# A change to a kernel

A Trainium2 kernel in raw Bass. Each change is traced through the code before it is run; then its result is given, and at the end why.

## The inputs

The reference program's inputs, by name, type and shape:

~~~text
x: float32 [64, 768]
src: int32 [2048]
dst: int32 [2048]
edge_attr_256: float32 [2048, 256]
edge_attr_32: float32 [2048, 32]
node_type_6: int32 [64]
L0_gnn_Wn: float32 [768, 768]
L0_gnn_bn: float32 [768]
L0_gnn_We: float32 [768, 256]
L0_gnn_be: float32 [768]
L0_gnn_W1: float32 [3, 768, 1536]
L0_gnn_b1: float32 [3, 768]
L0_gnn_ln_g: float32 [3, 768]
L0_gnn_ln_b: float32 [3, 768]
L0_gnn_W2: float32 [3, 768, 768]
L0_gnn_b2: float32 [3, 768]
L0_gnn_Wqkv: float32 [2304, 768]
L0_gnn_bqkv: float32 [2304]
L0_gnn_Wo: float32 [768, 768]
L0_gnn_bo: float32 [768]
L0_ffn_slots: float32 [64, 768]
L0_ffn_scale: float32 [64]
L0_ffn_fc1_weight: float32 [64, 768, 48]
L0_ffn_fc1_bias: float32 [64, 48]
L0_ffn_fc2_weight: float32 [64, 48, 768]
L0_ffn_fc2_bias: float32 [64, 768]
L0_ffn_norm_weight: float32 [768]
L1_gnn_W_type: float32 [6, 768, 768]
L1_gnn_b_type: float32 [6, 768]
L1_gnn_msg_W1: float32 [1536, 768]
L1_gnn_msg_b1: float32 [768]
L1_gnn_msg_W2: float32 [768, 768]
L1_gnn_msg_b2: float32 [768]
L1_gnn_edge_W1: float32 [32, 192]
L1_gnn_edge_b1: float32 [192]
L1_gnn_edge_W2: float32 [192, 1]
L1_gnn_edge_b2: float32 [1]
L1_gnn_agg_W1: float32 [768, 768]
L1_gnn_agg_b1: float32 [768]
L1_gnn_agg_W2: float32 [768, 768]
L1_gnn_agg_b2: float32 [768]
L1_gnn_out_W: float32 [768, 768]
L1_gnn_out_b: float32 [768]
L1_gnn_ln_g: float32 [768]
L1_gnn_ln_b: float32 [768]
L1_ffn_enc_w: float32 [768, 64]
L1_ffn_enc_b: float32 [64]
L1_ffn_sw_w: float32 [64, 8]
L1_ffn_sw_b: float32 [8]
L1_ffn_w1: float32 [8, 768, 64]
L1_ffn_b1: float32 [8, 64]
L1_ffn_w2: float32 [8, 64, 768]
L1_ffn_b2: float32 [8, 768]
~~~

## The kernel

This version passes the check below. Parts that the changes do not touch are left out, as marked.

~~~python
import concourse.bass as bass
from concourse import mybir
from contextlib import ExitStack
N = 64
E = 2048
D = 768
HALF = D // 2
P = 128
NI = D // P
NJ = NI // 2
L = 3
DE = 256
DA = 32
H4 = D // 4
HEADS = 8
DH = D // HEADS
HJ = HEADS // 2
F = 48
TYPES = 6
R = 64
X = 8
TE = E // P
NB = N * F // D
SB = N // 32
Q = D // 4
SLOT = 3 * D
RING = 13
EPS = 1e-5
ROW_BE, ROW_BN, ROW_B1, ROW_B2, ROW_BQKV, ROW_BO, ROW_FC1 = 0, 1, 2, 5, 8, 11, 12
ROW_TYPE, ROW_MSG1, ROW_AGG1, ROW_AGG2, ROW_OUT, ROW_FFN1, ROW_EDGE1 = 16, 22, 23, 24, 25, 26, 27
ROW_NORM, ROW_LNG, ROW_LNB, ROW_EDGE2 = 28, 29, 30, 31
ROW_MSG2, ROW_FFN2, ROW_FC2 = 32, 33, 64
C_G, C_B, C_ENCB, C_SCALE = 0, L * NI, 2 * L * NI, 2 * L * NI + 1
COL_PACK = 2 * L * NI + 2
def chunk(i):
    return 3 * (i % 2) + i // 2
def load_order():
    order = [("ef", 0), ("ef", 1), ("We", 0), ("Wn", 0), ("Wn", 1)]
    for l in range(L):
        order += [(f"W1a{l}", 0), (f"W1a{l}", 1), (f"W1b{l}", 0), (f"W1b{l}", 1), (f"W2{l}", 0), (f"W2{l}", 1)]
    order += [(f"W{c}", k) for c in "qkvo" for k in range(2)]
    order += [(f"fc1{b}", k) for b in range(NB) for k in range(2)]
    order += [(f"fc2{b}", k) for b in range(NB) for k in range(2)]
    order += [(f"Wt{t}", k) for t in range(TYPES) for k in range(2)]
    order += [("Wma", 0), ("Wmb", 0), ("Wma", 1), ("Wmb", 1)]
    order += [(w, k) for w in ("Wm2", "Wg1", "Wg2", "Wout", "w1", "w2") for k in range(2)]
    return order
def part_width(name):
    return {"ef": TE // 2 * DE, "We": 2 * D, "w1": 3 * X * R, "w2": 2 * D}.get(name, SLOT)
LOADS = load_order()
LOAD = {part: k for k, part in enumerate(LOADS)}
COMBINES = ["x0", "slots", "l0", "l1", "l2", "f0", "tok", "g1", "go", "f1"]
POWERS = ["x0", "slots", "l0", "l1", "l2", "f0", "tok", "g1", "go", "f1"]
TURNS = ["x0", "edges", "slots", "l0", "l1", "l2", "nodes", "attn", "tok", "xn1", "h", "msg", "agg1", "agg2", "h2", "x3"]
GATES = [2, 4, 6, 8]
CONSTS = ["ident", "mix", "iota", "blocks", "small", "pair", "fills", "slotmask", "probs"]
def build(nc, ins, out):
    fp32, bf16, i32, f32r = mybir.dt.float32, mybir.dt.bfloat16, mybir.dt.int32, mybir.dt.float32r
    ALU, ACT, AX = mybir.AluOpType, mybir.ActivationFunctionType, mybir.AxisListType
    ctx = ExitStack()
    with ctx:
        def sb(name, shape, dt=fp32):
            return ctx.enter_context(nc.sbuf_tensor(name, shape, dt))
        def bank(name):
            return ctx.enter_context(nc.psum_tensor(name, [P, 512], fp32))
        def sem(name):
            return ctx.enter_context(nc.semaphore(name))
        ring = sb("ring", [P, RING, SLOT])
        bias = sb("bias", [P, D])
# ... lines 70 to 72 left out
        x0 = sb("x0", [P, HALF])
        x1 = sb("x1", [P, HALF])
        x2 = sb("x2", [P, HALF])
        x3 = sb("x3", [P, HALF])
        nodes = sb("nodes", [P, HALF])
        row = sb("row", [P, HALF])
        keep = sb("keep", [P, HALF])
        hrow = sb("hrow", [P, HALF])
        tmp = sb("tmp", [P, HALF])
        cols = sb("cols", [P, NI, N])
        slots = sb("slots", [P, HALF])
        slots_t = sb("slots_t", [P, NI, N])
        edges2 = sb("edges2", [P, NJ, 4, N])
        comb = sb("comb", [P, NJ, 4, N])
# ... lines 87 to 99 left out
        pair = sb("pair", [P, E], f32r)
        pq = sb("pq", [P, 2, D], f32r)
# ... lines 102 to 105 left out
        gatesel = sb("gatesel", [P, N])
        routesel = sb("routesel", [P, N])
        ident = sb("ident", [P, P])
# ... lines 109 to 111 left out
        eps3 = sb("eps3", [P, 3])
        nhalf = sb("nhalf", [P, 1])
        slotmask = sb("slotmask", [P, NJ, P], bf16)
        scratch = sb("scratch", [P, 1])
        stat6 = sb("stat6", [P, 6])
        mv = sb("mv", [P, len(COMBINES), 2])
        sc = sb("sc", [P, len(COMBINES), 4])
        pin = sb("pin", [P, len(POWERS)])
        pout = sb("pout", [P, len(POWERS)])
# ... lines 121 to 147 left out
        msg = big[:, 0:3 * D].rearrange("p (k c) -> p k c", k=3)
# ... lines 149 to 158 left out
        pr = sb("pr", [P, X])
        cand = sb("cand", [P, X])
        route = sb("route", [P, X])
        route_pad = sb("route_pad", [N, P])
        T = [bank(f"T{k}") for k in range(3)]
        ACC = [bank(f"ACC{k}") for k in range(4)]
        SM = bank("SM")
        arrived = [sem(f"arrived{k}") for k in range(RING)]
        ring_used = sem("ring_used")
        x_in, idx_in, type_in, bias_in, col_in, tail_in = (sem(n) for n in ("x_in", "idx_in", "type_in", "bias_in", "col_in", "tail_in"))
        ew1_clear = sem("ew1_clear")
# ... lines 170 to 173 left out
        dve_link, act_link = sem("dve_link"), sem("act_link")
        stats_ready, combined, power_asked, power_done = sem("stats_ready"), sem("combined"), sem("power_asked"), sem("power_done")
        rows_ready, turned_a, turned_b, cols_a, cols_b = sem("rows_ready"), sem("turned_a"), sem("turned_b"), sem("cols_a"), sem("cols_b")
# ... lines 177 to 184 left out
        logits_made, logits_max, soft_made, soft_ready, soft_turned = sem("logits_made"), sem("logits_max"), sem("soft_made"), sem("soft_ready"), sem("soft_turned")
        weights_act, weights_dve, mixed_made, mixed_a, mixed_b = sem("weights_act"), sem("weights_dve"), sem("mixed_made"), sem("mixed_a"), sem("mixed_b")
        hid_made, hid_turned, hid_masked, y_ready, mix_out = sem("hid_made"), sem("hid_turned"), sem("hid_masked"), sem("y_ready"), sem("mix_out")
        typed_ready, typesel_ready, pq_dve = sem("typed_ready"), sem("typesel_ready"), sem("pq_dve")
        pair_turned, pq_round = sem("pair_turned"), sem("pq_round")
        pair_ready, gathered, msg_act, msg_dve, scattered = sem("pair_ready"), sem("gathered"), sem("msg_act"), sem("msg_dve"), sem("scattered")
        enc_made, enc_ready, route_made, route_max, route_exp = sem("enc_made"), sem("enc_ready"), sem("route_made"), sem("route_max"), sem("route_exp")
        route_ready, route_turned, routesel_ready = sem("route_ready"), sem("route_turned"), sem("routesel_ready")
        gelu_made, exp_turned, exp_cols, final_ready = sem("gelu_made"), sem("exp_turned"), sem("exp_cols"), sem("final_ready")
        def used(name, part=1):
            return LOAD[name, part] + 1
        def slot(name, part):
            k = LOAD[name, part]
            return ring[:, k % RING, 0:part_width(name)]
        def at(names, name):
            return names.index(name) + 1
        def halves(ap, n=HALF):
            return [(h, ap[h * N:(h + 1) * N, 0:n]) for h in range(2)]
        block = ctx.enter_context(nc.Block())
        @block.sync
        def _(sp):
            sp.dma_start(x0[:, :], ins["x"]).then_inc(x_in, 16)
            for k, (name, part) in enumerate(LOADS):
                if k >= RING:
                    sp.wait_ge(ring_used, k - RING + 1)
                src = ins[name]
                w = part_width(name)
                sp.dma_start(slot(name, part), src[:, part * w:(part + 1) * w]).then_inc(arrived[k % RING], 16)
            sp.wait_ge(final_ready, 1)
            sp.dma_start(out, row[:, :]).then_inc(out_done, 16)
            sp.wait_ge(out_done, 16)
# ... lines 216 to 218 left out
            def link(op):
                links[0] += 1
                op.then_inc(pool_link, 1)
                pool.wait_ge(pool_link, links[0])
            made = [0]
            def done(op):
                made[0] += 1
                op.then_inc(consts_made, 1)
                pool.wait_ge(consts_made, made[0])
            def diagonal(ap, base, pattern, fill):
                return nc.gpsimd.affine_select(out=ap, in_=ap, pattern=pattern, compare_op=ALU.not_equal, fill=fill,
                                               base=base, channel_multiplier=1)
# ... lines 231 to 245 left out
            def power(name):
                k = POWERS.index(name)
                pool.wait_ge(power_asked, k + 1)
                nc.gpsimd.tensor_tensor(pout[:, k:k + 1], pin[:, k:k + 1], nhalf[:, :], ALU.pow).then_inc(power_done, 1)
# ... lines 250 to 270 left out
            def gate_products(first, last):
                for u in range(first, last):
                    pool.wait_ge(gate_relu, u + 1)
                    if u >= 2:
                        pool.wait_ge(gate_red, u - 1)
                    nc.gpsimd.tensor_tensor(eprod[:, u % 2, :], ehid[:, u % 2, :], rows4[:, 3, :], ALU.mult).then_inc(gate_mult, 1)
# ... lines 277 to 286 left out
        def _(pe):
            def mm(o, lhsT, rhs, start=True, stop=True):
                return nc.tensor.matmul(o, lhsT, rhs, start=start, stop=stop)
            def ready(name, part):
                k = LOAD[name, part]
                pe.wait_ge(arrived[k % RING], 16 * (k // RING + 1))
            def combine(name, sums=False):
                k = COMBINES.index(name)
                pe.wait_ge(stats_ready, k + 1)
                last = mm(SM[:, 0:2], mean2[:, :], mv[:, k, :])
                if not sums:
                    last = mm(SM[:, 2:3], diff2[:, :], mv[:, k, 0:1])
                last.then_inc(combined, 1)
            def turn(name, src):
                pe.wait_ge(rows_ready, at(TURNS, name))
                for j in range(NJ):
                    o = T[j // 2][:, (j % 2) * P:(j % 2 + 1) * P]
                    last = nc.tensor.transpose(o, src[:, j * P:(j + 1) * P], ident[:, :])
                    if j == 1:
                        last.then_inc(turned_a, 1)
                last.then_inc(turned_b, 1)
            def pick(k, n=N):
                return ident[:, k:k + 1].to_broadcast([P, n])
            def add_bias(acc, k, stat=None, width=HALF, end=False):
                for h in range(2):
                    last = mm(acc[h * N:(h + 1) * N, 0:width], pick(k) if stat is None else stat,
                              bias[:, h * width:(h + 1) * width], True, end)
                return last
            def product(acc, stationary, name, turn_name=None, first=False, end=True, width=HALF, per=3, n=NI):
                for i in range(n):
                    if turn_name and i == 0:
                        pe.wait_ge(cols_a, at(TURNS, turn_name))
                    if turn_name and i == 4:
                        pe.wait_ge(cols_b, at(TURNS, turn_name))
                    if i % per == 0:
                        ready(name, i // per)
                    w = slot(name, i // per).rearrange("p (i c) -> p i c", i=per)
                    for h in range(2):
                        last = mm(acc[h * N:(h + 1) * N, 0:width], stationary(i),
                                  w[:, i % per, h * width:(h + 1) * width], first and i == 0, end and i == n - 1)
                    if i % per == per - 1:
                        last.then_inc(ring_used, 1)
            def chunks(t):
                return lambda i: t[:, i, :]
# ... lines 331 to 383 left out
            def gate_hidden(first, last):
                for u in range(first, last):
                    acc = ACC[2 + u % 2]
                    if u >= 2:
                        pe.wait_ge(gate_relu, u - 1)
                    mm(acc[:, 0:2 * H4], pick(ROW_EDGE1, P), bias[:, 0:2 * H4], True, False)
                    mm(acc[:, 0:2 * H4], ea[:, u // 2, :], ew1[:, (u % 2) * 2 * H4:(u % 2 + 1) * 2 * H4], False, True)\
                        .then_inc(gate_made, 1)
# ... lines 392 to 487 left out
            def turn_hidden(k):
                pe.wait_ge(hid_made, 2 * k + 2)
                for j in range(NJ):
                    last = nc.tensor.transpose(T[1 + k][:, j * P:(j + 1) * P], hid[:, k, j * P:(j + 1) * P], ident[:, :])
                last.then_inc(hid_turned, 1)
# ... lines 493 to 520 left out
            last.then_inc(mix_out, 1)
            pe.wait_ge(typesel_ready, 1)
            add_bias(ACC[0], None, typesel[:, :])
            combine("g1")
            turn("xn1", keep)
            for t in range(TYPES):
                pe.wait_ge(typed_ready, t + 1)
                product(ACC[0], lambda i: typed[:, t, i, :], f"Wt{t}", end=t == TYPES - 1)
            for f in range(2):
                mm(ACC[1 + f][N:P, 0:HALF], pick(ROW_MSG1), bias[:, f * HALF:(f + 1) * HALF], True, False)
            turn("h", hrow)
            pe.wait_ge(cols_a, at(TURNS, "h"))
            pe.wait_ge(cols_b, at(TURNS, "h"))
            for i in range(NI):
                if i % 3 == 0:
                    ready("Wma", i // 3)
                    ready("Wmb", i // 3)
                wa = slot("Wma", i // 3).rearrange("p (i c) -> p i c", i=3)
                wb = slot("Wmb", i // 3).rearrange("p (i c) -> p i c", i=3)
                for f in range(2):
                    cs = slice(f * HALF, (f + 1) * HALF)
                    last_a = mm(ACC[1 + f][0:N, 0:HALF], cols[:, i, :], wa[:, i % 3, cs], i == 0, i == NI - 1)
                    last_b = mm(ACC[1 + f][N:P, 0:HALF], cols[:, i, :], wb[:, i % 3, cs], False, i == NI - 1)
                if i % 3 == 2:
                    last_a.then_inc(ring_used, 1)
                    last_b.then_inc(ring_used, 1)
            banks = [(T[0], T[1]), (T[2], SM), (ACC[3], ACC[1])]
            def gather(t):
                if t >= 3:
                    pe.wait_ge(msg_act, t - 2)
                    pe.wait_ge(msg_dve, t - 2)
                for f in range(2):
                    for k in range(2):
                        last = mm(banks[t % 3][f][:, 0:HALF], pair[:, t * P:(t + 1) * P],
                                  pq[:, k, f * HALF:(f + 1) * HALF], k == 0, k == 1)
                last.then_inc(gathered, 1)
            def scatter(t):
                pe.wait_ge(msg_act, t + 1)
                pe.wait_ge(msg_dve, t + 1)
                for h in range(2):
                    last = mm(ACC[0][h * N:(h + 1) * N, 0:HALF], to_dst[:, t, :], msg[:, t % 3, h * HALF:(h + 1) * HALF],
                              t == 0, t == TE - 1)
                last.then_inc(scattered, 1)
            pe.wait_ge(pq_dve, 1)
            gather(0)
            gather(1)
            for t in range(TE):
                if t + 2 < TE:
                    gather(t + 2)
                scatter(t)
            pe.wait_ge(gsum_ready, 1)
            add_bias(ACC[1], None, gatesel[:, :])
            turn("msg", row)
            product(ACC[1], chunks(cols), "Wm2", "msg")
            add_bias(ACC[2], ROW_AGG1)
            turn("agg1", row)
            product(ACC[2], chunks(cols), "Wg1", "agg1")
            add_bias(ACC[1], ROW_AGG2)
            turn("agg2", row)
            product(ACC[1], chunks(cols), "Wg2", "agg2")
            add_bias(ACC[2], ROW_OUT)
            turn("h2", row)
            product(ACC[2], chunks(cols), "Wout", "h2")
            add_bias(ACC[0], ROW_FFN1, width=4 * R)
            combine("go")
            combine("f1")
            turn("x3", row)
            pe.wait_ge(encw_in, 16)
            pe.wait_ge(cols_a, at(TURNS, "x3"))
            pe.wait_ge(cols_b, at(TURNS, "x3"))
            for i in range(NI):
                last = mm(ACC[3][0:R, 0:N], encw[:, i, :], cols[:, i, :], i == 0, i == NI - 1)
# ... lines 593 to 596 left out
            product(ACC[0], chunks(cols), "w1", width=4 * R)
            pe.wait_ge(route_ready, 1)
            nc.tensor.transpose(ACC[3][:, 0:N], route_pad[:, :], ident[0:N, 0:N]).then_inc(route_turned, 1)
            pe.wait_ge(gelu_made, 1)
            for j in range(2):
                last = nc.tensor.transpose(T[0][:, j * P:(j + 1) * P], tmp[:, j * P:(j + 1) * P], ident[:, :])
            last.then_inc(exp_turned, 1)
            pe.wait_ge(routesel_ready, 1)
            add_bias(ACC[1], None, routesel[:, :])
            pe.wait_ge(exp_cols, 1)
            product(ACC[1], chunks(cols), "w2", per=2, n=4)
        @block.vector
        def _(dve):
            v = nc.vector
            links = [0]
            def link(op):
                links[0] += 1
                op.then_inc(dve_link, 1)
                dve.wait_ge(dve_link, links[0])
            def statistics(name, src, eps):
                k = COMBINES.index(name)
                link(v.bn_stats(stat6[:, :], src))
                v.bn_aggr(mv[:, k, :], stat6[:, :]).then_inc(stats_ready, 1)
                dve.wait_ge(combined, k + 1)
                if eps is None:
                    link(v.tensor_copy(sc[:, k, 0:3], SM[:, 0:3]))
                else:
                    link(v.tensor_tensor(sc[:, k, 0:3], SM[:, 0:3], eps[:, :], ALU.add))
            def moments(name, src):
                k = COMBINES.index(name)
                statistics(name, src, eps3)
                q = POWERS.index(name)
                v.scalar_tensor_tensor(out=pin[:, q:q + 1], in0=sc[:, k, 2:3], scalar=sc[:, k, 2:3], in1=sc[:, k, 1:2],
                                       op0=ALU.mult, op1=ALU.add).then_inc(power_asked, 1)
            def root(name):
                q = POWERS.index(name)
                dve.wait_ge(power_done, q + 1)
                return pout[:, q:q + 1]
            def normalise(dst, name, src):
                r = root(name)
                k = COMBINES.index(name)
                return v.tensor_scalar(dst, src, sc[:, k, 0:1], r, ALU.subtract, ALU.mult)
            def collect(name, dst=None):
                dve.wait_ge(turned_a, at(TURNS, name))
                v.tensor_copy(cols[:, 0:4, :] if dst is None else dst, T[0][:, 0:4 * N]).then_inc(cols_a, 1)
            def sums_root(name, src, squares, least):
                k, q = COMBINES.index(name), POWERS.index(name)
                link(v.tensor_tensor_reduce(out=squares, in0=src, in1=src, scale=1.0, scalar=0.0, op0=ALU.mult,
                                            op1=ALU.add, accum_out=mv[:, k, 0:1]))
                v.tensor_copy(mv[:, k, 1:2], mv[:, k, 0:1]).then_inc(stats_ready, 1)
                dve.wait_ge(combined, k + 1)
                v.tensor_scalar(pin[:, q:q + 1], SM[:, 0:1], 2.0, least, ALU.mult, ALU.max).then_inc(power_asked, 1)
# ... lines 649 to 657 left out
            def onehot(o, c0):
                return v.tensor_tensor(o, idxf[:, c0:c0 + TE].unsqueeze(2).to_broadcast([P, TE, N]),
                                       irow[:, :].unsqueeze(1).to_broadcast([P, TE, N]), ALU.is_equal)
# ... lines 661 to 769 left out
            v.tensor_scalar(row[:, :], tmp[:, :], root("tok"), None, ALU.mult).then_inc(rows_ready, 1)
# ... lines 771 to 796 left out
            moments("g1", x2[:, :])
            normalise(keep[:, :], "g1", x2[:, :]).then_inc(rows_ready, 1)
            collect("xn1")
            dve.wait_ge(cols_a, at(TURNS, "xn1"))
            dve.wait_ge(cols_b, at(TURNS, "xn1"))
            for t in range(TYPES):
                v.tensor_tensor(typed[:, t, :, :], cols[:, :, :], typemask[:, t, :].unsqueeze(1).to_broadcast([P, NI, N]),
                                ALU.mult).then_inc(typed_ready, 1)
            dve.wait_ge(ring_used, used(f"Wt{TYPES - 1}"))
            v.tensor_copy(hrow[:, :], ACC[0][:, 0:HALF]).then_inc(rows_ready, 1)
            collect("h")
            dve.wait_ge(rows_kept, 4)
            link(v.tensor_tensor(x2[:, :], x2[:, :], rows4[:, 2, :], ALU.add))
            dve.wait_ge(ring_used, used("Wmb"))
            link(v.tensor_copy(pq[:, 0, HALF:D], ACC[2][:, 0:HALF]))
            v.tensor_tensor(pq[:, 1, HALF:D], ACC[2][:, 0:HALF], pq[:, 0, HALF:D].bitcast(fp32), ALU.subtract)
            dve.wait_ge(pq_round, 1)
            v.tensor_tensor(pq[:, 1, 0:HALF], ACC[1][:, 0:HALF], pq[:, 0, 0:HALF].bitcast(fp32), ALU.subtract)\
                .then_inc(pq_dve, 1)
            second = [T[1], SM, ACC[1]]
            for t in range(TE):
                dve.wait_ge(gathered, t + 1)
                if t >= 3:
                    dve.wait_ge(scattered, t - 2)
                v.tensor_scalar(msg[:, t % 3, HALF:D], second[t % 3][:, 0:HALF], gate[:, t:t + 1], 0.0, ALU.mult, ALU.max)\
                    .then_inc(msg_dve, 1)
            dve.wait_ge(scattered, TE)
            v.tensor_copy(row[:, :], ACC[0][:, 0:HALF]).then_inc(rows_ready, 1)
            collect("msg")
            dve.wait_ge(ring_used, used("Wm2"))
            v.tensor_copy(row[:, :], ACC[1][:, 0:HALF]).then_inc(rows_ready, 1)
            collect("agg1")
            dve.wait_ge(ring_used, used("Wg1"))
            v.tensor_scalar(row[:, :], ACC[2][:, 0:HALF], 0.0, None, ALU.max).then_inc(rows_ready, 1)
            collect("agg2")
            dve.wait_ge(ring_used, used("Wg2"))
            v.tensor_tensor(row[:, :], ACC[1][:, 0:HALF], hrow[:, :], ALU.add).then_inc(rows_ready, 1)
            collect("h2")
            dve.wait_ge(ring_used, used("Wout"))
            link(v.tensor_tensor(tmp[:, :], ACC[2][:, 0:HALF], keep[:, :], ALU.add))
            moments("go", tmp[:, :])
            ko = COMBINES.index("go")
            link(v.scalar_tensor_tensor(out=hrow[:, :], in0=tmp[:, :], scalar=sc[:, ko, 0:1], in1=rows4[:, 1, :],
                                        op0=ALU.subtract, op1=ALU.mult))
            link(v.scalar_tensor_tensor(out=x3[:, :], in0=hrow[:, :], scalar=root("go"), in1=x2[:, :],
                                        op0=ALU.mult, op1=ALU.add))
            moments("f1", x3[:, :])
            normalise(row[:, :], "f1", x3[:, :]).then_inc(rows_ready, 1)
            collect("x3")
            dve.wait_ge(enc_made, 1)
            v.tensor_scalar(enc_t[:, :, :], ACC[3][0:R, 0:N].unsqueeze(1).to_broadcast([R, 2, N]),
                            colp[0:R, C_ENCB:C_ENCB + 1], None, ALU.add).then_inc(enc_ready, 1)
            dve.wait_ge(route_made, 1)
            link(v.tensor_tensor(lg[:, :], T[2][:, 0:X], tail[:, 0:X], ALU.add))
            v.tensor_reduce(small[:, 4:5], lg[:, :], AX.X, ALU.max, negate=True).then_inc(route_max, 1)
            dve.wait_ge(route_exp, 1)
            link(v.reciprocal(small[:, 6:7], small[:, 5:6]))
# ... lines 854 to 857 left out
            link(v.tensor_reduce(mx[:, 0:1], cand[:, :], AX.X, ALU.max))
            link(v.tensor_scalar(route[:, :], cand[:, :], mx[:, 0:1], small[:, 7:8], ALU.is_equal, ALU.mult))
            v.tensor_copy(route_pad[:, ROW_FFN2:ROW_FFN2 + X], route[0:N, :]).then_inc(route_ready, 1)
            dve.wait_ge(act_link, 1)
            for h in range(2):
                rows = slice(h * N, (h + 1) * N)
                last = v.tensor_tensor(tmp[rows, 0:4 * R].rearrange("p (e r) -> p e r", e=4),
                                       hrow[rows, 0:4 * R].rearrange("p (e r) -> p e r", e=4),
                                       route[rows, 4 * h:4 * h + 4].unsqueeze(2).to_broadcast([N, 4, R]), ALU.mult)
            last.then_inc(gelu_made, 1)
            dve.wait_ge(route_turned, 1)
            v.tensor_copy(routesel[:, :], ACC[3][:, 0:N]).then_inc(routesel_ready, 1)
            dve.wait_ge(exp_turned, 1)
            v.tensor_copy(cols[:, 0:4, :], T[0][:, 0:4 * N].rearrange("p (i n) -> p i n", n=N)).then_inc(exp_cols, 1)
            dve.wait_ge(ring_used, used("w2"))
            v.tensor_tensor(row[:, :], ACC[1][:, 0:HALF], x3[:, :], ALU.add).then_inc(final_ready, 1)
        @block.scalar
        def _(act):
            a = nc.scalar
            def copy(dst, src):
                return a.activation(dst, src, ACT.Copy)
            def collect(name, dst=None):
                act.wait_ge(turned_b, at(TURNS, name))
                copy(cols[:, 4:6, :] if dst is None else dst,
                     T[1][:, 0:2 * N].rearrange("p (i n) -> p i n", n=N)).then_inc(cols_b, 1)
# ... lines 883 to 909 left out
            def gate_hidden(first, last):
                for u in range(first, last):
                    act.wait_ge(gate_made, u + 1)
                    if u >= 2:
                        act.wait_ge(gate_mult, u - 1)
                    a.activation(ehid[:, u % 2, :], ACC[2 + u % 2][:, 0:2 * H4], ACT.Relu).then_inc(gate_relu, 1)
# ... lines 916 to 953 left out
            for c in range(4):
                rows = slice(32 * c, 32 * c + 32)
                copy(combine_w[rows, c % 2, :, c // 2 * N:(c // 2 + 1) * N],
                     T[0][rows, P:(1 + SB) * P].rearrange("p (k n) -> p k n", k=SB)[:, :, 0:N]).then_inc(weights_act, 1)
            for b in range(NB):
                act.wait_ge(ring_used, used(f"fc1{b}"))
                a.activation(hid[:, b // 2, b % 2 * Q:(b % 2 + 1) * Q], ACC[b][:, 0:Q], ACT.Gelu).then_inc(hid_made, 1)
            for k in range(SB):
                act.wait_ge(ring_used, used(f"fc2{2 * k + 1}"))
                copy(mixed[:, k, :], ACC[k][:, 0:Q]).then_inc(y_ready, 1)
            collect("xn1")
            collect("h")
            act.wait_ge(ring_used, used("Wmb"))
            copy(pq[:, 0, 0:HALF], ACC[1][:, 0:HALF]).then_inc(pq_round, 1)
            first = [T[0], T[2], ACC[3]]
            act.wait_ge(gate_ready, 1)
            for t in range(TE):
                act.wait_ge(gathered, t + 1)
                if t >= 3:
                    act.wait_ge(scattered, t - 2)
                a.activation(msg[:, t % 3, 0:HALF], first[t % 3][:, 0:HALF], ACT.Relu, scale=gate[:, t:t + 1]).then_inc(msg_act, 1)
            for name in ("msg", "agg1", "agg2", "h2", "x3"):
                collect(name)
            act.wait_ge(route_max, 1)
            a.activation(pe_[:, :], lg[:, :], ACT.Exp, bias=small[:, 4:5], accum_out=small[:, 5:6]).then_inc(route_exp, 1)
            act.wait_ge(ring_used, used("w1"))
            a.activation(hrow[:, 0:4 * R], ACC[0][:, 0:4 * R], ACT.Gelu).then_inc(act_link, 1)
def _weight(w, groups=1):
    import numpy as np
    rows, cols = w.shape
    n = rows // P
    half = n // 2
    order = [half * (i % 2) + i // 2 for i in range(n)]
    return np.ascontiguousarray(w.reshape(n, P, cols)[order].transpose(1, 0, 2)).reshape(P, n * cols)
def _halves(x):
    import numpy as np
    return np.ascontiguousarray(x.reshape(N, 2, HALF).transpose(1, 0, 2)).reshape(P, HALF)
def kernel(**inputs):
# ... lines 992 to 1013 left out
        a[f"fc2{b}"] = fc2[b]
    for t in range(TYPES):
        a[f"Wt{t}"] = _weight(g["L1_gnn_W_type"][t])
    a["Wma"], a["Wmb"] = _weight(g["L1_gnn_msg_W1"][:D]), _weight(g["L1_gnn_msg_W1"][D:])
    for k, n in (("Wm2", "msg_W2"), ("Wg1", "agg_W1"), ("Wg2", "agg_W2"), ("Wout", "out_W")):
        a[k] = _weight(g["L1_gnn_" + n])
    a["w1"] = _weight(g["L1_ffn_w1"].transpose(1, 0, 2).reshape(D, X * R))
# ... lines 1021 to 1023 left out
    bias = np.zeros((P, D), np.float32)
    bias[ROW_BE], bias[ROW_BN], bias[ROW_BO] = g["L0_gnn_be"], g["L0_gnn_bn"], g["L0_gnn_bo"]
# ... lines 1026 to 1029 left out
    bias[ROW_MSG1], bias[ROW_MSG2] = g["L1_gnn_msg_b1"], g["L1_gnn_msg_b2"]
    bias[ROW_AGG1], bias[ROW_AGG2], bias[ROW_OUT] = g["L1_gnn_agg_b1"], g["L1_gnn_agg_b2"], g["L1_gnn_out_b"]
# ... lines 1032 to 1034 left out
    bias[ROW_NORM], bias[ROW_LNG], bias[ROW_LNB] = g["L0_ffn_norm_weight"], g["L1_gnn_ln_g"], g["L1_gnn_ln_b"]
# ... lines 1036 to 1052 left out
    for name, v in a.items():
        v = np.ascontiguousarray(v)
        arrays[f"in_{name}"] = v
        ins[name] = nc.dram_tensor(f"in_{name}", v.shape, mybir.dt.from_np(v.dtype), kind="ExternalInput").ap()
    out = nc.dram_tensor("out", (P, HALF), mybir.dt.float32, kind="ExternalOutput").ap()
# ... lines 1058 to 1062 left out
~~~

## The check

Each version is built for the chip and then run in the instruction-level simulator with its race detector on. The run must end, and the outputs must be finite and agree with the reference within bounds. A version can fail by a data race, a semaphore race, a deadlock, NaN or inf, wrong values, a read of memory that it has not written, or a refusal by the build. The simulator fills memory that was never written with NaN and refuses most reads of bytes that still belong to an earlier tile. The race detector takes semaphore waits and drains, with what follows from them, as order. Queue order serves between TensorE's matmuls and transposes, except in the row-tile case below; on another engine it does not order a compute instruction's write after an earlier compute instruction's read, whatever the distance. It also counts as data races, when nothing orders them, two engines on one PSUM bank and 32-partition quadrant, reads included; two matmuls from different row tiles of one tiling mode into one bank and quadrant; and two Pool instructions in which different Q7 cores both read or both write the same 16 partitions, the cores being counted from each operand's start partition. A wait on an engine's compute instruction covers its earlier compute instructions. Most reads of SBUF or PSUM bytes last written under another tensor's name are refused, padding included.

## Change 1, to the kernel above

~~~diff
--- before.py
+++ after.py
@@ -42,7 +42,7 @@
     order += [(f"fc1{b}", k) for b in range(NB) for k in range(2)]
     order += [(f"fc2{b}", k) for b in range(NB) for k in range(2)]
     order += [(f"Wt{t}", k) for t in range(TYPES) for k in range(2)]
-    order += [("Wma", 0), ("Wmb", 0), ("Wma", 1), ("Wmb", 1)]
+    order += [("Wm", k) for k in range(4)]
     order += [(w, k) for w in ("Wm2", "Wg1", "Wg2", "Wout", "w1", "w2") for k in range(2)]
     return order
 def part_width(name):
@@ -51,7 +51,9 @@
 LOAD = {part: k for k, part in enumerate(LOADS)}
 COMBINES = ["x0", "slots", "l0", "l1", "l2", "f0", "tok", "g1", "go", "f1"]
 POWERS = ["x0", "slots", "l0", "l1", "l2", "f0", "tok", "g1", "go", "f1"]
-TURNS = ["x0", "edges", "slots", "l0", "l1", "l2", "nodes", "attn", "tok", "xn1", "h", "msg", "agg1", "agg2", "h2", "x3"]
+TURNS = ["x0", "edges", "slots", "l0", "l1", "l2", "nodes", "attn", "tok", "xn1", "h", "x3"]
+CHAIN = ["Wm2", "Wg1", "Wg2", "Wout"]
+LEFT = 2 * P
 GATES = [2, 4, 6, 8]
 CONSTS = ["ident", "mix", "iota", "blocks", "small", "pair", "fills", "slotmask", "probs"]
 def build(nc, ins, out):
@@ -80,6 +82,8 @@
         hrow = sb("hrow", [P, HALF])
         tmp = sb("tmp", [P, HALF])
         cols = sb("cols", [P, NI, N])
+        cols2 = sb("cols2", [P, NI, N])
+        hbias = sb("hbias", [P, HALF])
         slots = sb("slots", [P, HALF])
         slots_t = sb("slots_t", [P, NI, N])
         edges2 = sb("edges2", [P, NJ, 4, N])
@@ -114,6 +118,7 @@
         slotmask = sb("slotmask", [P, NJ, P], bf16)
         scratch = sb("scratch", [P, 1])
         stat6 = sb("stat6", [P, 6])
+        stat6b = sb("stat6b", [P, 2, 6])
         mv = sb("mv", [P, len(COMBINES), 2])
         sc = sb("sc", [P, len(COMBINES), 4])
         pin = sb("pin", [P, len(POWERS)])
@@ -159,10 +164,12 @@
         pr = sb("pr", [P, X])
         cand = sb("cand", [P, X])
         route = sb("route", [P, X])
+        route4 = sb("route4", [P, X // 2])
         route_pad = sb("route_pad", [N, P])
         T = [bank(f"T{k}") for k in range(3)]
         ACC = [bank(f"ACC{k}") for k in range(4)]
         SM = bank("SM")
+        chain_acc = [(ACC[1], ACC[3]), (ACC[2], T[2])]
         arrived = [sem(f"arrived{k}") for k in range(RING)]
         ring_used = sem("ring_used")
         x_in, idx_in, type_in, bias_in, col_in, tail_in = (sem(n) for n in ("x_in", "idx_in", "type_in", "bias_in", "col_in", "tail_in"))
@@ -185,9 +192,12 @@
         logits_made, logits_max, soft_made, soft_ready, soft_turned = sem("logits_made"), sem("logits_max"), sem("soft_made"), sem("soft_ready"), sem("soft_turned")
         weights_act, weights_dve, mixed_made, mixed_a, mixed_b = sem("weights_act"), sem("weights_dve"), sem("mixed_made"), sem("mixed_a"), sem("mixed_b")
         hid_made, hid_turned, hid_masked, y_ready, mix_out = sem("hid_made"), sem("hid_turned"), sem("hid_masked"), sem("y_ready"), sem("mix_out")
-        typed_ready, typesel_ready, pq_dve = sem("typed_ready"), sem("typesel_ready"), sem("pq_dve")
-        pair_turned, pq_round = sem("pair_turned"), sem("pq_round")
-        pair_ready, gathered, msg_act, msg_dve, scattered = sem("pair_ready"), sem("gathered"), sem("msg_act"), sem("msg_dve"), sem("scattered")
+        typed_ready, typesel_ready = sem("typed_ready"), sem("typesel_ready")
+        pair_turned, pq_left, pq_round, pq_rest = (sem(n) for n in ("pair_turned", "pq_left", "pq_round", "pq_rest"))
+        tail_bias = sem("tail_bias")
+        left_made, left_ready, left_turned, left_cols = (sem(n) for n in ("left_made", "left_ready", "left_turned", "left_cols"))
+        right_ready, right_turned, right_cols = (sem(n) for n in ("right_ready", "right_turned", "right_cols"))
+        pair_ready, gathered_left, gathered_right, msg_act, msg_dve, scattered = sem("pair_ready"), sem("gathered_left"), sem("gathered_right"), sem("msg_act"), sem("msg_dve"), sem("scattered")
         enc_made, enc_ready, route_made, route_max, route_exp = sem("enc_made"), sem("enc_ready"), sem("route_made"), sem("route_max"), sem("route_exp")
         route_ready, route_turned, routesel_ready = sem("route_ready"), sem("route_turned"), sem("routesel_ready")
         gelu_made, exp_turned, exp_cols, final_ready = sem("gelu_made"), sem("exp_turned"), sem("exp_cols"), sem("final_ready")
@@ -526,34 +536,31 @@
             for t in range(TYPES):
                 pe.wait_ge(typed_ready, t + 1)
                 product(ACC[0], lambda i: typed[:, t, i, :], f"Wt{t}", end=t == TYPES - 1)
+            add_bias(T[2], ROW_AGG2, end=True)
+            add_bias(ACC[3], ROW_OUT, end=True).then_inc(tail_bias, 1)
             for f in range(2):
                 mm(ACC[1 + f][N:P, 0:HALF], pick(ROW_MSG1), bias[:, f * HALF:(f + 1) * HALF], True, False)
             turn("h", hrow)
             pe.wait_ge(cols_a, at(TURNS, "h"))
             pe.wait_ge(cols_b, at(TURNS, "h"))
-            for i in range(NI):
-                if i % 3 == 0:
-                    ready("Wma", i // 3)
-                    ready("Wmb", i // 3)
-                wa = slot("Wma", i // 3).rearrange("p (i c) -> p i c", i=3)
-                wb = slot("Wmb", i // 3).rearrange("p (i c) -> p i c", i=3)
-                for f in range(2):
-                    cs = slice(f * HALF, (f + 1) * HALF)
-                    last_a = mm(ACC[1 + f][0:N, 0:HALF], cols[:, i, :], wa[:, i % 3, cs], i == 0, i == NI - 1)
-                    last_b = mm(ACC[1 + f][N:P, 0:HALF], cols[:, i, :], wb[:, i % 3, cs], False, i == NI - 1)
-                if i % 3 == 2:
-                    last_a.then_inc(ring_used, 1)
-                    last_b.then_inc(ring_used, 1)
+            def pq_product(k):
+                ready("Wm", k)
+                w = slot("Wm", k).rearrange("p (i a c) -> p i a c", i=3, a=2)
+                f = k // 2
+                for i in range(3 * (k % 2), 3 * (k % 2) + 3):
+                    mm(ACC[1 + f][0:N, 0:HALF], cols[:, i, :], w[:, i % 3, 0, :], i == 0, i == NI - 1)
+                    last = mm(ACC[1 + f][N:P, 0:HALF], cols[:, i, :], w[:, i % 3, 1, :], False, i == NI - 1)
+                last.then_inc(ring_used, 1)
             banks = [(T[0], T[1]), (T[2], SM), (ACC[3], ACC[1])]
-            def gather(t):
+            def gather(t, f):
                 if t >= 3:
-                    pe.wait_ge(msg_act, t - 2)
-                    pe.wait_ge(msg_dve, t - 2)
-                for f in range(2):
-                    for k in range(2):
-                        last = mm(banks[t % 3][f][:, 0:HALF], pair[:, t * P:(t + 1) * P],
-                                  pq[:, k, f * HALF:(f + 1) * HALF], k == 0, k == 1)
-                last.then_inc(gathered, 1)
+                    pe.wait_ge((msg_act, msg_dve)[f], t - 2)
+                for k in range(2):
+                    if t == 0 and f == 1:
+                        pe.wait_ge((pq_round, pq_rest)[k], 1)
+                    last = mm(banks[t % 3][f][:, 0:HALF], pair[:, t * P:(t + 1) * P],
+                              pq[:, k, f * HALF:(f + 1) * HALF], k == 0, k == 1)
+                last.then_inc((gathered_left, gathered_right)[f], 1)
             def scatter(t):
                 pe.wait_ge(msg_act, t + 1)
                 pe.wait_ge(msg_dve, t + 1)
@@ -561,26 +568,63 @@
                     last = mm(ACC[0][h * N:(h + 1) * N, 0:HALF], to_dst[:, t, :], msg[:, t % 3, h * HALF:(h + 1) * HALF],
                               t == 0, t == TE - 1)
                 last.then_inc(scattered, 1)
-            pe.wait_ge(pq_dve, 1)
-            gather(0)
-            gather(1)
+            for k in range(3):
+                pq_product(k)
+            pe.wait_ge(pq_left, 1)
+            gather(0, 0)
+            gather(1, 0)
+            pq_product(3)
+            gather(0, 1)
+            gather(1, 1)
             for t in range(TE):
                 if t + 2 < TE:
-                    gather(t + 2)
+                    gather(t + 2, 0)
+                    gather(t + 2, 1)
                 scatter(t)
+            def turn_left(src):
+                n = turns[0]
+                pe.wait_ge(left_ready, n + 1)
+                for j in range(2):
+                    last = nc.tensor.transpose(T[0][:, j * P:(j + 1) * P], src[:, j * P:(j + 1) * P], ident[:, :])
+                last.then_inc(left_turned, 1)
+            def turn_right(src):
+                n = turns[0]
+                pe.wait_ge(right_ready, n + 1)
+                nc.tensor.transpose(T[1][:, 0:P], src[:, LEFT:HALF], ident[:, :]).then_inc(right_turned, 1)
+                turns[0] += 1
+            turns = [0]
             pe.wait_ge(gsum_ready, 1)
-            add_bias(ACC[1], None, gatesel[:, :])
-            turn("msg", row)
-            product(ACC[1], chunks(cols), "Wm2", "msg")
-            add_bias(ACC[2], ROW_AGG1)
-            turn("agg1", row)
-            product(ACC[2], chunks(cols), "Wg1", "agg1")
-            add_bias(ACC[1], ROW_AGG2)
-            turn("agg2", row)
-            product(ACC[1], chunks(cols), "Wg2", "agg2")
-            add_bias(ACC[2], ROW_OUT)
-            turn("h2", row)
-            product(ACC[2], chunks(cols), "Wout", "h2")
+            def chain_bias(n, stat):
+                for side, (lo, hi) in enumerate(((0, LEFT), (LEFT, HALF))):
+                    for h in range(2):
+                        mm(chain_acc[n % 2][side][h * N:(h + 1) * N, 0:hi - lo], stat,
+                           bias[:, h * HALF + lo:h * HALF + hi], True, False)
+            chain_bias(0, gatesel[:, :])
+            turn_left(row)
+            turn_right(row)
+            chain_bias(1, pick(ROW_AGG1))
+            for n, name in enumerate(CHAIN):
+                turned = (cols, cols2)[n % 2]
+                for side, (lo, hi) in enumerate(((0, LEFT), (LEFT, HALF))):
+                    for i in range(NI):
+                        if side == 0 and i == 0:
+                            pe.wait_ge(left_cols, n + 1)
+                        if side == 0 and i == 4:
+                            pe.wait_ge(right_cols, n + 1)
+                        if side == 0 and i % 3 == 0:
+                            ready(name, i // 3)
+                        if side == 1 and i == 4 and n < len(CHAIN) - 1:
+                            turn_left(row)
+                        w = slot(name, i // 3).rearrange("p (i c) -> p i c", i=3)
+                        for h in range(2):
+                            last = mm(chain_acc[n % 2][side][h * N:(h + 1) * N, 0:hi - lo], turned[:, i, :],
+                                      w[:, i % 3, h * HALF + lo:h * HALF + hi], n >= 2 and i == 0, i == NI - 1)
+                        if side == 1 and i % 3 == 2:
+                            last.then_inc(ring_used, 1)
+                    if side == 0:
+                        last.then_inc(left_made, 1)
+                if n < len(CHAIN) - 1:
+                    turn_right(row)
             add_bias(ACC[0], ROW_FFN1, width=4 * R)
             combine("go")
             combine("f1")
@@ -597,12 +641,12 @@
             product(ACC[0], chunks(cols), "w1", width=4 * R)
             pe.wait_ge(route_ready, 1)
             nc.tensor.transpose(ACC[3][:, 0:N], route_pad[:, :], ident[0:N, 0:N]).then_inc(route_turned, 1)
+            pe.wait_ge(routesel_ready, 1)
+            add_bias(ACC[1], None, routesel[:, :])
             pe.wait_ge(gelu_made, 1)
             for j in range(2):
                 last = nc.tensor.transpose(T[0][:, j * P:(j + 1) * P], tmp[:, j * P:(j + 1) * P], ident[:, :])
             last.then_inc(exp_turned, 1)
-            pe.wait_ge(routesel_ready, 1)
-            add_bias(ACC[1], None, routesel[:, :])
             pe.wait_ge(exp_cols, 1)
             product(ACC[1], chunks(cols), "w2", per=2, n=4)
         @block.vector
@@ -613,18 +657,22 @@
                 links[0] += 1
                 op.then_inc(dve_link, 1)
                 dve.wait_ge(dve_link, links[0])
-            def statistics(name, src, eps):
+            def statistics(name, src, eps, pieces=None):
                 k = COMBINES.index(name)
-                link(v.bn_stats(stat6[:, :], src))
-                v.bn_aggr(mv[:, k, :], stat6[:, :]).then_inc(stats_ready, 1)
+                if pieces is None:
+                    link(v.bn_stats(stat6[:, :], src))
+                    v.bn_aggr(mv[:, k, :], stat6[:, :]).then_inc(stats_ready, 1)
+                else:
+                    link(v.bn_stats(pieces[:, 1, :], src))
+                    v.bn_aggr(mv[:, k, :], pieces[:, :, :]).then_inc(stats_ready, 1)
                 dve.wait_ge(combined, k + 1)
                 if eps is None:
                     link(v.tensor_copy(sc[:, k, 0:3], SM[:, 0:3]))
                 else:
                     link(v.tensor_tensor(sc[:, k, 0:3], SM[:, 0:3], eps[:, :], ALU.add))
-            def moments(name, src):
+            def moments(name, src, pieces=None):
                 k = COMBINES.index(name)
-                statistics(name, src, eps3)
+                statistics(name, src, eps3, pieces)
                 q = POWERS.index(name)
                 v.scalar_tensor_tensor(out=pin[:, q:q + 1], in0=sc[:, k, 2:3], scalar=sc[:, k, 2:3], in1=sc[:, k, 1:2],
                                        op0=ALU.mult, op1=ALU.add).then_inc(power_asked, 1)
@@ -805,36 +853,55 @@
             dve.wait_ge(ring_used, used(f"Wt{TYPES - 1}"))
             v.tensor_copy(hrow[:, :], ACC[0][:, 0:HALF]).then_inc(rows_ready, 1)
             collect("h")
+            dve.wait_ge(tail_bias, 1)
             dve.wait_ge(rows_kept, 4)
+            v.tensor_tensor(hbias[:, :], T[2][:, 0:HALF], hrow[:, :], ALU.add)
+            v.tensor_tensor(keep[:, :], ACC[3][:, 0:HALF], keep[:, :], ALU.add)
             link(v.tensor_tensor(x2[:, :], x2[:, :], rows4[:, 2, :], ALU.add))
-            dve.wait_ge(ring_used, used("Wmb"))
-            link(v.tensor_copy(pq[:, 0, HALF:D], ACC[2][:, 0:HALF]))
-            v.tensor_tensor(pq[:, 1, HALF:D], ACC[2][:, 0:HALF], pq[:, 0, HALF:D].bitcast(fp32), ALU.subtract)
+            dve.wait_ge(ring_used, used("Wm", 1))
+            link(v.tensor_copy(pq[:, 0, 0:HALF], ACC[1][:, 0:HALF]))
+            v.tensor_tensor(pq[:, 1, 0:HALF], ACC[1][:, 0:HALF], pq[:, 0, 0:HALF].bitcast(fp32), ALU.subtract)\
+                .then_inc(pq_left, 1)
             dve.wait_ge(pq_round, 1)
-            v.tensor_tensor(pq[:, 1, 0:HALF], ACC[1][:, 0:HALF], pq[:, 0, 0:HALF].bitcast(fp32), ALU.subtract)\
-                .then_inc(pq_dve, 1)
+            v.tensor_tensor(pq[:, 1, HALF:D], ACC[2][:, 0:HALF], pq[:, 0, HALF:D].bitcast(fp32), ALU.subtract)\
+                .then_inc(pq_rest, 1)
             second = [T[1], SM, ACC[1]]
             for t in range(TE):
-                dve.wait_ge(gathered, t + 1)
+                dve.wait_ge(gathered_right, t + 1)
                 if t >= 3:
                     dve.wait_ge(scattered, t - 2)
                 v.tensor_scalar(msg[:, t % 3, HALF:D], second[t % 3][:, 0:HALF], gate[:, t:t + 1], 0.0, ALU.mult, ALU.max)\
                     .then_inc(msg_dve, 1)
+            def left_out(n):
+                dve.wait_ge(left_turned, n + 1)
+                v.tensor_copy((cols, cols2)[n % 2][:, 0:4, :], T[0][:, 0:LEFT]).then_inc(left_cols, 1)
             dve.wait_ge(scattered, TE)
-            v.tensor_copy(row[:, :], ACC[0][:, 0:HALF]).then_inc(rows_ready, 1)
-            collect("msg")
-            dve.wait_ge(ring_used, used("Wm2"))
-            v.tensor_copy(row[:, :], ACC[1][:, 0:HALF]).then_inc(rows_ready, 1)
-            collect("agg1")
-            dve.wait_ge(ring_used, used("Wg1"))
-            v.tensor_scalar(row[:, :], ACC[2][:, 0:HALF], 0.0, None, ALU.max).then_inc(rows_ready, 1)
-            collect("agg2")
-            dve.wait_ge(ring_used, used("Wg2"))
-            v.tensor_tensor(row[:, :], ACC[1][:, 0:HALF], hrow[:, :], ALU.add).then_inc(rows_ready, 1)
-            collect("h2")
+            v.tensor_copy(row[:, 0:LEFT], ACC[0][:, 0:LEFT]).then_inc(left_ready, 1)
+            left_out(0)
+            for n, name in enumerate(CHAIN[:-1]):
+                for side, cs in enumerate((slice(0, LEFT), slice(LEFT, HALF))):
+                    if side == 0:
+                        dve.wait_ge(left_made, n + 1)
+                        dve.wait_ge(right_turned, n + 1)
+                    else:
+                        dve.wait_ge(ring_used, used(name))
+                    acc = chain_acc[n % 2][side][:, 0:cs.stop - cs.start]
+                    if name == "Wm2":
+                        op = v.tensor_copy(row[:, cs], acc)
+                    elif name == "Wg1":
+                        op = v.tensor_scalar(row[:, cs], acc, 0.0, None, ALU.max)
+                    else:
+                        op = v.tensor_tensor(row[:, cs], acc, hbias[:, cs], ALU.add)
+                    op.then_inc(left_ready if side == 0 else right_ready, 1)
+                    if side == 0:
+                        left_out(n + 1)
+            acc = chain_acc[(len(CHAIN) - 1) % 2]
+            dve.wait_ge(left_made, len(CHAIN))
+            link(v.tensor_tensor(tmp[:, 0:LEFT], acc[0][:, 0:LEFT], keep[:, 0:LEFT], ALU.add))
+            v.bn_stats(stat6b[:, 0, :], tmp[:, 0:LEFT])
             dve.wait_ge(ring_used, used("Wout"))
-            link(v.tensor_tensor(tmp[:, :], ACC[2][:, 0:HALF], keep[:, :], ALU.add))
-            moments("go", tmp[:, :])
+            link(v.tensor_tensor(tmp[:, LEFT:HALF], acc[1][:, 0:HALF - LEFT], keep[:, LEFT:HALF], ALU.add))
+            moments("go", tmp[:, LEFT:HALF], stat6b)
             ko = COMBINES.index("go")
             link(v.scalar_tensor_tensor(out=hrow[:, :], in0=tmp[:, :], scalar=sc[:, ko, 0:1], in1=rows4[:, 1, :],
                                         op0=ALU.subtract, op1=ALU.mult))
@@ -858,15 +925,16 @@
             link(v.tensor_reduce(mx[:, 0:1], cand[:, :], AX.X, ALU.max))
             link(v.tensor_scalar(route[:, :], cand[:, :], mx[:, 0:1], small[:, 7:8], ALU.is_equal, ALU.mult))
             v.tensor_copy(route_pad[:, ROW_FFN2:ROW_FFN2 + X], route[0:N, :]).then_inc(route_ready, 1)
-            dve.wait_ge(act_link, 1)
             for h in range(2):
                 rows = slice(h * N, (h + 1) * N)
-                last = v.tensor_tensor(tmp[rows, 0:4 * R].rearrange("p (e r) -> p e r", e=4),
-                                       hrow[rows, 0:4 * R].rearrange("p (e r) -> p e r", e=4),
-                                       route[rows, 4 * h:4 * h + 4].unsqueeze(2).to_broadcast([N, 4, R]), ALU.mult)
-            last.then_inc(gelu_made, 1)
+                last = v.tensor_copy(route4[rows, :], route[rows, 4 * h:4 * h + 4])
+            link(last)
             dve.wait_ge(route_turned, 1)
             v.tensor_copy(routesel[:, :], ACC[3][:, 0:N]).then_inc(routesel_ready, 1)
+            dve.wait_ge(act_link, 1)
+            v.tensor_tensor(tmp[:, 0:4 * R].rearrange("p (e r) -> p e r", e=4),
+                            hrow[:, 0:4 * R].rearrange("p (e r) -> p e r", e=4),
+                            route4[:, :].unsqueeze(2).to_broadcast([P, 4, R]), ALU.mult).then_inc(gelu_made, 1)
             dve.wait_ge(exp_turned, 1)
             v.tensor_copy(cols[:, 0:4, :], T[0][:, 0:4 * N].rearrange("p (i n) -> p i n", n=N)).then_inc(exp_cols, 1)
             dve.wait_ge(ring_used, used("w2"))
@@ -963,17 +1031,22 @@
                 copy(mixed[:, k, :], ACC[k][:, 0:Q]).then_inc(y_ready, 1)
             collect("xn1")
             collect("h")
-            act.wait_ge(ring_used, used("Wmb"))
-            copy(pq[:, 0, 0:HALF], ACC[1][:, 0:HALF]).then_inc(pq_round, 1)
+            act.wait_ge(ring_used, used("Wm", 3))
+            copy(pq[:, 0, HALF:D], ACC[2][:, 0:HALF]).then_inc(pq_round, 1)
             first = [T[0], T[2], ACC[3]]
             act.wait_ge(gate_ready, 1)
             for t in range(TE):
-                act.wait_ge(gathered, t + 1)
+                act.wait_ge(gathered_left, t + 1)
                 if t >= 3:
                     act.wait_ge(scattered, t - 2)
                 a.activation(msg[:, t % 3, 0:HALF], first[t % 3][:, 0:HALF], ACT.Relu, scale=gate[:, t:t + 1]).then_inc(msg_act, 1)
-            for name in ("msg", "agg1", "agg2", "h2", "x3"):
-                collect(name)
+            act.wait_ge(scattered, TE)
+            act.wait_ge(left_ready, 1)
+            copy(row[:, LEFT:HALF], ACC[0][:, LEFT:HALF]).then_inc(right_ready, 1)
+            for n in range(len(CHAIN)):
+                act.wait_ge(right_turned, n + 1)
+                copy((cols, cols2)[n % 2][:, 4:6, :], T[1][:, 0:2 * N].rearrange("p (i n) -> p i n", n=N)).then_inc(right_cols, 1)
+            collect("x3")
             act.wait_ge(route_max, 1)
             a.activation(pe_[:, :], lg[:, :], ACT.Exp, bias=small[:, 4:5], accum_out=small[:, 5:6]).then_inc(route_exp, 1)
             act.wait_ge(ring_used, used("w1"))
@@ -1014,7 +1087,8 @@
         a[f"fc2{b}"] = fc2[b]
     for t in range(TYPES):
         a[f"Wt{t}"] = _weight(g["L1_gnn_W_type"][t])
-    a["Wma"], a["Wmb"] = _weight(g["L1_gnn_msg_W1"][:D]), _weight(g["L1_gnn_msg_W1"][D:])
+    both = [_weight(w).reshape(P, NI, 2, HALF) for w in (g["L1_gnn_msg_W1"][:D], g["L1_gnn_msg_W1"][D:])]
+    a["Wm"] = np.stack(both, axis=2).transpose(0, 3, 1, 2, 4).reshape(P, 4 * SLOT)
     for k, n in (("Wm2", "msg_W2"), ("Wg1", "agg_W1"), ("Wg2", "agg_W2"), ("Wout", "out_W")):
         a[k] = _weight(g["L1_gnn_" + n])
     a["w1"] = _weight(g["L1_ffn_w1"].transpose(1, 0, 2).reshape(D, X * R))
~~~

### Trace

1. Hunks in order.
- `load_order`: four `("Wm", k)` parts replace the interleaved Wma/Wmb.
- `TURNS` loses msg, agg1, agg2, h2; `CHAIN` and `LEFT` = 256 are new.
- New tensors: `cols2`, `hbias`, `stat6b`, `route4`. `chain_acc` = (ACC1, ACC3), (ACC2, T2).
- Semaphores: `pq_dve` and `gathered` go; pq_left, pq_rest, tail_bias, gathered_left/right and the left_*/right_* names come.
- PE: early biases into T2 and ACC3, `pq_product`, split gather, chain in two column sides, `add_bias(ACC[1], None, routesel)` moved up.
- DVE: `statistics` with pieces; hbias/keep; pq; chain; route4.
- ACT: pq right half, gathered_left, row right, right_cols.
- Host: packing of `Wm`.

2. Does the `Wm` layout match its reader? Each `_weight` becomes [P, 6, 2, 384] as (i, f, c). `np.stack(..., axis=2)` gives (i, a, f, c), and `transpose(0, 3, 1, 2, 4)` gives (f, i, a, c). One f is 6*2*384 = 4608 = two slots. The reader uses f = k//2, i = 3*(k%2).., and the view (i a c) with i=3, a=2: 2304 columns. They match. Four loads replace four loads, released by PE in order k = 0..3, so `ring_used` still counts in LOADS order. `used("Wm", 1)` means that f=0 is complete.

3. Early biases. PE writes T2 and ACC3 after the Wt products. `turn` uses only T0 and T1, so "h" does not touch them. DVE waits `tail_bias` 1 and computes `hbias` = T2 + hrow and keep = ACC3 + keep. Is hrow ordered after its own DVE write? `collect("h")` waits turned_a 11, which follows PE's wait on rows_ready 11. The xn1 transposes of keep came before that too. The next writers of T2 and ACC3 are gather(1,0) and gather(2,0); both follow `pe.wait_ge(pq_left, 1)`, a later DVE instruction that covers the reads. Earlier readers of T2 and ACC3 are partly in left-out lines; the printed ones (ACT's Relu in `gate_hidden` and its Gelu of ACC[3]) are covered by hid_made, which PE waited on.

4. pq. DVE waits Wm part 1, copies and subtracts from ACC1 while PE writes ACC2: separate banks. The copy is linked before the subtract, and pq_left covers both. gather(0,0) goes to T0 and gather(1,0) to T2; T0's reader was released by cols_a. PE then runs `pq_product(3)`, after which ACT copies ACC2 to pq[0, right] and increments pq_round. DVE waits that before reading ACC2, so the two never meet in the bank. gather(0,1) waits pq_round for k=0 and pq_rest for k=1; gather(1,1) follows in queue. No cycle: ACT needs only Wm 3, DVE only pq_round.

5. Gather loop. For t=3, f=0 rewrites T0 and waits msg_act 1; f=1 rewrites T1 and waits msg_dve 1. Those are precisely the engines reading each side. At t=15 the wait is 13, for the t=12 reader. t=2 reuses ACC3 and ACC1, read before pq_left. The msg slots keep their `scattered` t-2 waits, and scatter still waits both engines.

6. Chain start. After scatter(15), which waited msg_act and msg_dve at 16, every gather bank is free. chain_bias(0) writes ACC1[0:256] and ACC3[0:128], and chain_bias(1) writes ACC2 and T2. Could DVE and ACT collide on ACC0? DVE's copy of the left part increments left_ready; ACT waits left_ready 1 before reading the rest. right_ready 1 is ACT's, later ones DVE's. Can increments mix? DVE's first needs right_turned 1, hence PE past right_ready 1. The order is fixed. Likewise left_ready's second increment lies beyond ACT's wait on its first.

7. Chain, n=0. left_out(0) puts T0's 256 columns (i = 0..3) in cols; ACT puts T1's 128 (i = 4, 5). PE does side 0 over i=0..5, then left_made 1. DVE waits left_made 1 and right_turned 1, reads ACC1, writes row left, left_ready 2. PE is on ACC3 then. At side 1, i=4, turn_left with turns[0]=1 waits left_ready 2; DVE's read of T0 in left_out(0) is earlier on DVE and so covered. left_out(1) writes cols2, while PE still reads cols for i=4, 5. Each weight slot is released in side 1 only, after side 0 has used it. DVE waits used("Wm2"), reads ACC3, right_ready 2. turn_right rewrites T1, whose ACT reader was covered by right_cols 1.

8. Chain, n=1 and on. n=1 uses ACC2 and T2, accumulating on its biases. left_out(2) writes cols after left_turned 3, past all PE reads of cols in n=0; ACT's write follows right_turned 3. n=2 returns to ACC1/ACC3 with start at i=0: DVE's n=0 reads were covered by right_ready 2. Its missing bias is in hbias. n=3 restarts ACC2/T2, whose n=1 reads precede right_ready 3; ROW_OUT is in keep. No turn follows n=3, and left_cols and right_cols both reach 4.

9. Do start flags clear a neighbour's sum? h=0 writes partitions 0..63, h=1 64..127: separate quadrants. The Trainium skill's PSUM page says first_mm clears bank times written quadrants, so the other half and the other side's bank keep their bits.

10. Tail statistics. tmp left is linked, then bn_stats goes to stat6b[:, 0]. The link on tmp right covers that bn_stats; bn_stats to piece 1 is linked; bn_aggr reads [P, 2, 6]. The pieces have 256 and 128 elements: does the mean weigh them? The Trainium skill does not say how bn_aggr weights; a six-value record that carries counts would make it correct. This stays the one unproven operand. SM is free since msg t=13.

11. x3 and after. rows_ready has its twelfth increment at f1, matching x3 = 12 in TURNS; the turned and cols counters shrink alike. T0 and T1 are free through left_cols 4 and right_cols 4. ACT's cols write follows turned_b, after n=2. T2 for the router was read by DVE before stats_ready "go".

12. route4. Both half copies read a linked `route`; link(last) covers both. The wide product then reads hrow (act_link) and route4 from partition 0. PE order: route_turned, routesel_ready, bias, gelu_made. DVE order: route_turned, routesel_ready, act_link, gelu_made. ACT needs only w1. These agree, so no deadlock. ACC1's last reader, n=2 side 0, is long past.

13. New memory is 1536 + 1536 + 48 + 16 bytes per partition; the total cannot be formed. About ten semaphores are added.

14. No fault was found. The riskiest new access is row/T0 reuse within one chain step, closed by `dve.wait_ge(right_turned, n + 1)` and left_ready; the residual doubt is bn_aggr over unequal pieces and unseen lines. The forecast is a pass.

Verdict before the run: it passes the check (chance of passing: 83 in 100).

### Result

The version passed the check.

## Why change 1 passed

A near version failed with a data race:

~~~text
PsumBankConflict: PSUM bank conflict (core 0): Activation READ(ACC0) and the earlier DVE READ(ACC0) both use PSUM bank 3, partitions 0-31, and nothing orders them: the earlier instruction is DVE instruction #160 and engine Activation is only synchronized with DVE instructions through #159.
Prior Instruction I-1879 : DVE TensorCopy wait:S[scattered]>=16 out=[dt.float32@row_set:[[384, 128], [1, 256]]] in=[dt.float32@ACC0_set:[[512, 128], [1, 256]]]  update:S[left_ready]++1
[cut]
~~~

From that version to this one (the hunks that bear on the fault; 5 others are left out):

~~~diff
--- before.py
+++ after.py
@@ -1035,4 +1042,5 @@
                 a.activation(msg[:, t % 3, 0:HALF], first[t % 3][:, 0:HALF], ACT.Relu, scale=gate[:, t:t + 1]).then_inc(msg_act, 1)
             act.wait_ge(scattered, TE)
+            act.wait_ge(left_ready, 1)
             copy(row[:, LEFT:HALF], ACC[0][:, LEFT:HALF]).then_inc(right_ready, 1)
             for n in range(len(CHAIN)):
~~~

The riskiest place is the hand-over of ACC0 after the last scatter. The old kernel read ACC0 with one engine: `v.tensor_copy(row[:, :], ACC[0][:, 0:HALF])`. Now DVE reads columns 0:LEFT and ACT reads `ACC[0][:, LEFT:HALF]`. Both wait for `scattered` 16, which orders each after PE but not one after the other. Disjoint columns do not help: the rule in the check, which the Trainium skill's PSUM page also states for the chip, counts two engines on one bank and quadrant, reads included.

`act.wait_ge(left_ready, 1)` closes it, because the first `left_ready` increment sits on DVE's own copy. The near version lacks that line. Its message names exactly this pair: an Activation READ(ACC0), and the DVE TensorCopy that waits `S[scattered]>=16` and updates `S[left_ready]`, with Activation synchronised only through DVE instruction #159 while the copy is #160.

The wait cannot pass on another increment. DVE's second `left_ready` follows `dve.wait_ge(right_turned, n + 1)`, and that transpose needs ACT's `right_ready`. No cycle arises, since DVE's copy waits on nothing from ACT's half.

The trace in hindsight. Step 6 decided it: it asked whether DVE and ACT could meet on ACC0 and closed the question with the `left_ready` wait, which is the line the near version lacks. Step 14 named row/T0 reuse as the riskiest access, although the near run failed on the ACC0 pair that step 6 had closed.

Step 10 rested on a guess that bn_aggr weighs pieces of 256 and 128 columns; the pass settles the values in the simulator only. Steps 3 and 11 rested partly on left-out lines, for the earlier T2 and ACC3 readers and the router's use of T2. Step 13 left the space total open; the build accepted it.

To carry over. When one engine's read of a PSUM bank is split between two engines, look for a wait between the two readers: a shared wait on the producer and disjoint columns do not order them.
